# A change to a kernel

A Trainium2 kernel in Tile. Each change is traced through the code before it is run; then its result is given, and at the end why.

## The inputs

From the reference program:

~~~python
kernel_name = 'mk_xattn_ffn_d2_seqx_r4_e4d80d'
~~~

The reference program's inputs, by name, type and shape:

~~~text
x: float32 [2, 1024, 256]
ctx_768: float32 [2, 77, 192]
mask_BxS2_bk0: bool [2, 77]
L0_xattn_Wq: float32 [256, 256]
L0_xattn_bq: float32 [256]
L0_xattn_Wk: float32 [192, 256]
L0_xattn_bk: float32 [256]
L0_xattn_Wv: float32 [192, 256]
L0_xattn_bv: float32 [256]
L0_xattn_Wo: float32 [256, 256]
L0_xattn_bo: float32 [256]
L0_ffn_W1: float32 [1024, 256]
L0_ffn_b1: float32 [1024]
L0_ffn_W2: float32 [256, 1024]
L0_ffn_b2: float32 [256]
L1_xattn_ln_x_g: float32 [192]
L1_xattn_ln_x_b: float32 [192]
L1_xattn_ln_l_g: float32 [256]
L1_xattn_ln_l_b: float32 [256]
L1_xattn_qn_g: float32 [64]
L1_xattn_kn_g: float32 [64]
L1_xattn_Wq: float32 [256, 256]
L1_xattn_Wkv: float32 [512, 192]
L1_xattn_Wlkv: float32 [512, 256]
L1_xattn_Wo: float32 [256, 256]
L1_xattn_bo: float32 [256]
L1_ffn_gate_w: float32 [8, 256]
L1_ffn_gate_b: float32 [8]
L1_ffn_w1: float32 [8, 256, 1024]
L1_ffn_b1: float32 [8, 1024]
L1_ffn_w3: float32 [8, 256, 1024]
L1_ffn_b3: float32 [8, 1024]
L1_ffn_w2: float32 [8, 512, 256]
L1_ffn_b2: float32 [8, 256]
L1_ffn_sw1: float32 [256, 1024]
L1_ffn_sb1: float32 [1024]
L1_ffn_sw3: float32 [256, 1024]
L1_ffn_sb3: float32 [1024]
L1_ffn_sw2: float32 [512, 256]
L1_ffn_sb2: float32 [256]
~~~

## The kernel

This version passes the check below. Parts that the changes do not touch are left out, as marked.

~~~python
from contextlib import ExitStack
import concourse.bass as bass
import concourse.tile as tile
from concourse import mybir
from concourse._compat import with_exitstack
from concourse.bass import ts
from concourse.masks import make_identity
FP = mybir.dt.float32
BF = mybir.dt.bfloat16
U8 = mybir.dt.uint8
U32 = mybir.dt.uint32
I32 = mybir.dt.int32
AF = mybir.ActivationFunctionType
ALU = mybir.AluOpType
AX = mybir.AxisListType
PSUM = bass.MemoryType.PSUM
P = 128
B, S, D = 2, 1024, 256
NT = B * S // P
TB = S // P
KV, DC = 77, 192
HC = DC // 2
H0 = 8
H1, DH1 = 4, 64
HID = 1024
NE, I = 8, 512
NX = NE + 1
IC = I // P
NK = S + KV
REG = B * S
NS = 2 * B * S // P + NE - 1
RT = NE * REG + NE * P
W = D + 1 + NE
LN_EPS = 1e-5
Q_EPS = 1e-5
RMS_EPS = 1e-8
QB = 127.0
ALPHA, LIMIT = 1.702, 7.0
MAGIC = 12582912.0
FLT_MAX = 3.4028234663852886e38
C_BQ, C_BK, C_LG, C_LB, C_XG, C_XB, C_QG, C_KG = 0, 2, 4, 6, 8, 10, 12, 13
C_B1 = 14
C_B3 = C_B1 + 8
C_BV = C_B3 + 8
C_N = C_BV + 2
R_BO, R_BV, R_B1, R_B2, R_LBO, R_GB = 0, 256, 512, 1536, 1792, 2048
R_QG = R_GB + NE
R_KG = R_QG + 64
R_N = R_KG + 64
@with_exitstack
def tile_kernel(ctx: ExitStack, tc: tile.TileContext, a, out):
    nc = tc.nc
    const = ctx.enter_context(tc.tile_pool(name="const", bufs=1))
    small = ctx.enter_context(tc.tile_pool(name="small", bufs=2))
    dram = ctx.enter_context(tc.tile_pool(name="dram", bufs=1, space=bass.MemoryType.DRAM))
    esr = ctx.enter_context(ExitStack())
    rpool = esr.enter_context(tc.tile_pool(name="rows", bufs=1))
    esw = ctx.enter_context(ExitStack())
    first1 = esw.enter_context(tc.tile_pool(name="p0w", bufs=1))
    def load(name, shape, src, eng=None, pool=None):
        t = (pool or first1).tile(shape, FP, name=name, tag=name)
        (eng or nc.sync).dma_start(t, src)
        return t
    def chunks(name, p):
        return a[name].rearrange("(c p) e -> p c e", p=p)
# ... lines 66 to 69 left out
    xs = const.tile([P, NT, D], FP, name="xs", tag="xs")
    x = [xs[:, t, :] for t in range(NT)]
    def load_tokens(g):
        nc.sync.dma_start(
            xs[:, 4 * g : 4 * g + 4, :], a["x"][ts(g, 4 * P), :].rearrange("(t p) d -> p t d", p=P)
        )
# ... lines 76 to 86 left out
    ident = const.tile([P, P], FP, name="ident", tag="ident")
    make_identity(nc, ident)
    ones = const.tile([P, P], FP, name="ones", tag="ones")
    nc.gpsimd.memset(ones, 1.0)
    eps = const.tile([P, 1], FP, name="eps", tag="eps")
    nc.gpsimd.memset(eps, LN_EPS)
    xd = dram.tile([RT, W], FP, name="xd")
    spare_i = const.tile([P, 1], I32, name="spare_i", tag="spare_i")
    nc.gpsimd.iota(spare_i, pattern=[[0, 1]], base=B * S, channel_multiplier=1)
    empty = const.tile([P, 1, W], FP, name="empty", tag="empty")
    nc.gpsimd.memset(empty, 0.0)
    nc.gpsimd.tensor_copy(empty[:, 0, D : D + 1], spare_i)
    def ln_stats(srcs, n, p=P):
        mv = small.tile([P, TB, 2], FP, name="mv", tag="mv")
        rstd = small.tile([P, TB], FP, name="rstd", tag="rstd")
        for i in range(n):
            st = small.tile([P, 6], FP, name="st", tag="st", bufs=4)
            nc.vector.bn_stats(st[:p], srcs[i])
            nc.vector.bn_aggr(mv[:p, i, :], st[:p])
        nc.scalar.activation(rstd[:p, :n], mv[:p, :n, 1], AF.Sqrt, bias=eps[:p])
        nc.vector.reciprocal(rstd[:p, :n], rstd[:p, :n])
        return mv, rstd
    def ln_apply(dst, src, mv, rstd, i, p=P):
        nc.vector.tensor_scalar(
            dst, src, mv[:p, i, 0:1], rstd[:p, i : i + 1], ALU.subtract, ALU.mult
        )
    with ExitStack() as es:
        one = es.enter_context(tc.tile_pool(name="p0c", bufs=1, reuse_waits="tile"))
        pool = es.enter_context(tc.tile_pool(name="p0", bufs=2, reuse_waits="tile"))
        ps_x = es.enter_context(tc.tile_pool(name="ps_x0", bufs=1, space=PSUM))
        ps_t = es.enter_context(tc.tile_pool(name="ps_t0", bufs=2, space=PSUM))
        ps_h = es.enter_context(tc.tile_pool(name="ps_h0", bufs=2, space=PSUM))
        ps_o = es.enter_context(tc.tile_pool(name="ps_o0", bufs=1, space=PSUM))
        magic = one.tile([P, 1], FP, name="magic")
        nc.gpsimd.memset(magic, MAGIC)
        nomagic = one.tile([P, 1], FP, name="nomagic")
        nc.gpsimd.memset(nomagic, -MAGIC)
        NC = B * KV
        kvT = {}
        v0 = one.tile([KV, B, D], FP, name="v0")
        mT = one.tile([P, 2, NC], FP, name="mT")
        qb = one.tile([KV, B], FP, name="qb")
        def context_side(name, w, at):
            kvT[name] = one.tile([P, 2, NC], FP, name=name)
            for ec in range(2):
                pk = ps_t.tile([P, 512], FP, name="pk", tag="t")
                for c in range(2):
                    nc.tensor.matmul(
                        pk[:, :NC], w[:, c, ts(ec, P)], ctxT[:, c, :], start=(c == 0), stop=(c == 1)
                    )
                nc.scalar.activation(
                    kvT[name][:, ec, :], pk[:, :NC], AF.Identity, bias=cols[:, at + ec : at + ec + 1]
                )
        def keys():
            context_side("kT0", wk, C_BK)
            kT = kvT["kT0"]
            for dc in range(2):
                pk = ps_t.tile([P, 512], FP, name="pm", tag="t")
# ... lines 145 to 149 left out
            pk = ps_x.tile([P, 512], FP, name="pqb", tag="x")
# ... lines 151 to 160 left out
        def values_folded():
            context_side("vT0", wv, C_BV)
            for b in range(B):
                pv = ps_o.tile([P, D], FP, name="pv", tag="o")
                for c in range(2):
                    nc.tensor.matmul(
                        pv[:KV], kvT["vT0"][:, c, ts(b, KV)], wo[:, c, :], start=(c == 0), stop=(c == 1)
                    )
                nc.vector.tensor_tensor(v0[:, b, :], pv[:KV], bo0, ALU.add)
        scale = float(1.0 / (D // H0) ** 0.5)
        G = NT // 4
        stats, xnTs, ps = {}, {}, {}
        def measured(g):
            stats[g] = ln_stats(x[4 * g : 4 * g + 4], 4)
        def turned_tokens(g):
            mv, rstd = stats.pop(g)
            xnT = pool.tile([P, 2, 512], FP, name="xnT")
            for pair in range(2):
                pt = ps_t.tile([P, 2, 2, P], FP, name="pt", tag="t")
                for k in range(2):
                    i = 2 * pair + k
                    y = pool.tile([P, D], FP, name="y0")
# ... lines 183 to 187 left out
        def softmax(g):
            b, xnT = g // 2, xnTs.pop(g)
            s2 = ps_h.tile([P, 2, 512], FP, name="s", tag="h")
# ... lines 191 to 194 left out
            sT = pool.tile([KV, 512], FP, name="sT")
# ... lines 196 to 199 left out
            nm = small.tile([P, 4], FP, name="nm0")
            nc.vector.tensor_reduce(nm, s, AX.X, ALU.max, negate=True)
            nc.vector.tensor_scalar_mul(nm, nm, scale)
            p = pool.tile([P, 4, KV], FP, name="p", bufs=3)
            den = small.tile([P, 4], FP, name="den", bufs=3)
# ... lines 205 to 215 left out
        mv1 = one.tile([P, NT, 2], FP, name="mv1")
        rstd1 = one.tile([P, NT], FP, name="rstd1")
        xn = one.tile([P, NT, D], FP, name="xn1")
        ax = one.tile([P, NT], FP, name="ax")
        qx = one.tile([P, NT], FP, name="qx")
        def output(g):
            b, (p, den) = g // 2, ps.pop(g)
            pp = ps_x.tile([P, 512], FP, name="pp", tag="x")
            for k in range(4):
                nc.tensor.transpose(pp[:KV, ts(k, P)], p[:, k, :], ident)
            pT = pool.tile([KV, 512], FP, name="pT")
            nc.scalar.copy(pT, pp[:KV])
            for k in range(4):
                t = 4 * g + k
                py = ps_o.tile([P, D], FP, name="py", tag="o")
                nc.tensor.matmul(py, pT[:, ts(k, P)], v0[:, b, :], start=True, stop=True)
                nc.vector.scalar_tensor_tensor(
                    x[t], py, den[:, k : k + 1], x[t], ALU.mult, ALU.add
                )
                st = small.tile([P, 6], FP, name="st", tag="st", bufs=4)
                nc.vector.bn_stats(st, x[t])
                nc.vector.bn_aggr(mv1[:, t, :], st)
                nc.vector.tensor_scalar(xn[:, t, :], x[t], mv1[:, t, 0:1], None, ALU.subtract)
            gs = slice(4 * g, 4 * g + 4)
            nc.vector.tensor_reduce(ax[:, gs], xn[:, gs, :], AX.X, ALU.max, apply_absolute_value=True)
        def magnitude(name, w, n, m):
            wt = one.tile([P, n, m], BF, name=f"{name}_b")
            tot = one.tile([P, 1], FP, name=f"{name}_tot")
            nc.scalar.activation(wt, w, AF.Abs, accum_out=tot)
            pw = ps_o.tile([P, D], FP, name="pw", tag="o")
            nc.tensor.matmul(pw[:, :1], ones, tot, start=True, stop=True)
            ws = one.tile([P, 1], FP, name=f"{name}_s")
            nc.vector.tensor_scalar(ws, pw[:, :1], 1.0 / (P * n * m), Q_EPS, ALU.mult, ALU.max)
            inv = one.tile([P, 1], FP, name=f"{name}_inv")
            nc.vector.reciprocal(inv, ws)
            return wt, ws, inv
        def ternary(w, wt, inv):
            nc.scalar.activation(w, w, AF.Identity, bias=magic, scale=inv)
            nc.vector.tensor_scalar(w, w, MAGIC + 1.0, MAGIC - 1.0, ALU.min, ALU.max)
            nc.scalar.activation(wt, w, AF.Identity, bias=nomagic)
        def pieces(dst, src, rem, n):
            for j in range(n):
                nc.vector.tensor_copy(dst(j), src)
                if j < n - 1:
                    nc.vector.tensor_tensor(rem, src, dst(j), ALU.subtract)
                    src = rem
        NJ = 3
        b9 = one.tile([NJ * NJ, HID], BF, name="b9")
        def bias_pieces():
            bp = one.tile([P, NJ, HID // P], BF, name="bp")
            brem = one.tile([P, HID // P], FP, name="brem")
            pieces(lambda j: bp[:, j, :], bcol, brem, NJ)
            bp_d = dram.tile([NJ, HID], BF, name="bp_d")
            nc.gpsimd.dma_start(bp_d.rearrange("j (p n) -> p j n", p=P), bp)
            for i in range(NJ):
                nc.gpsimd.dma_start(b9[NJ * i : NJ * i + NJ, :], bp_d)
        def scales(b):
            bs = slice(b * TB, (b + 1) * TB)
            am, q, rs = ax[:, bs], qx[:, bs], rstd1[:, bs]
            nc.scalar.activation(rs, mv1[:, bs, 1], AF.Sqrt, bias=eps)
            nc.vector.reciprocal(rs, rs)
            nc.vector.tensor_tensor(am, am, rs, ALU.mult)
            nc.vector.tensor_scalar(am, am, Q_EPS, 1.0 / QB, ALU.max, ALU.mult)
            nc.vector.reciprocal(q, am)
            nc.vector.tensor_tensor(q, q, rs, ALU.mult)
            nc.vector.tensor_scalar(am, am, ws1, None, ALU.mult)
            r = one.tile([P, TB], FP, name="r")
            nc.vector.reciprocal(r, am)
            r3 = one.tile([P, NJ, TB], BF, name="r3")
            pieces(lambda j: r3[:, j, :], r, r, NJ)
            r9 = one.tile([P, TB, NJ, NJ], FP, name="r9")
            for i in range(NJ):
                nc.vector.tensor_copy(
                    r9[:, :, i, :], r3[:, i, :].unsqueeze(2).to_broadcast([P, TB, NJ])
                )
            rT = one.tile([NJ * NJ, TB * P], BF, name="rT", bufs=2)
            for g in range(2):
                pr = ps_t.tile([P, 512], FP, name="pr", tag="t")
# ... lines 294 to 299 left out
        def first(t, rT):
            nc.gpsimd.tensor_tensor(x[t], x[t], rows[:, :D], ALU.add)
            xq = pool.tile([P, D], FP, name="xq")
            nc.vector.tensor_scalar(xq, xn[:, t, :], qx[:, t : t + 1], MAGIC, ALU.mult, ALU.add)
            pt = ps_x.tile([P, 512], FP, name="ptx", tag="x")
            for c in range(2):
                nc.tensor.transpose(pt[:, ts(c, P)], xq[:, ts(c, P)], ident)
            xqT = pool.tile([P, 2, P], BF, name="xqT")
# ... lines 308 to 310 left out
            ph = ps_h.tile([P, 2, 512], FP, name="ph", tag="h")
            for n in range(2):
                nc.tensor.matmul(
                    ph[:, n, :], rT[:, ts(t % TB, P)], b9[:, ts(n, 512)], start=True, stop=False
                )
                for c in range(2):
# ... lines 317 to 320 left out
        def middle(t, ph):
            h = pool.tile([P, HID], FP, name="h", bufs=3)
# ... lines 323 to 325 left out
            if t == 1:
                fill = nc.sync.dma_start(
                    xd.rearrange("(n p) w -> p n w", p=P), empty.to_broadcast([P, RT // P, W])
                )
                tc.add_manual_dep(
# ... lines 331 to 336 left out
        def requantised(h):
            ah = small.tile([P, 2], FP, name="ah", bufs=4)
            nc.vector.tensor_reduce(ah[:, 0:1], h, AX.X, ALU.max, apply_absolute_value=True)
            nc.vector.tensor_scalar(ah[:, 0:1], ah[:, 0:1], Q_EPS, 1.0 / QB, ALU.max, ALU.mult)
            nc.vector.reciprocal(ah[:, 1:2], ah[:, 0:1])
            nc.vector.tensor_scalar(ah[:, 0:1], ah[:, 0:1], ws2, None, ALU.mult)
            nc.scalar.activation(h, h, AF.Identity, bias=magic, scale=ah[:, 1:2])
            return h, ah
        def second(t, hq, ah):
            hqT = pool.tile([P, 8, P], BF, name="hqT")
            for half in range(2):
                pt = ps_t.tile([P, 4, P], FP, name="pth", tag="t")
# ... lines 349 to 355 left out
            py = ps_o.tile([P, D], FP, name="py1", tag="o")
# ... lines 357 to 366 left out
        w1, ws1, inv1 = magnitude("w1", wf[0], 2, HID)
        softmax(1)
        output(0)
        for g in (2, 3):
            measured(g)
        ternary(wf[0], w1, inv1)
        output(1)
        bias_pieces()
        w2, ws2, inv2 = magnitude("w2", wf[1], 8, D)
        turned_tokens(2)
        rTs = {0: scales(0)}
        softmax(2)
        ternary(wf[1], w2, inv2)
        turned_tokens(3)
        softmax(3)
        rest = {1: lambda: output(2), 3: lambda: output(3), 5: lambda: rTs.update({1: scales(1)})}
        phs, hs, qs2 = {}, {}, {}
        for n in range(NT + 3):
            if n < NT:
                phs[n] = first(n, rTs[n // TB])
            if 0 <= n - 1 < NT:
                hs[n - 1] = middle(n - 1, phs.pop(n - 1))
            if 0 <= n - 2 < NT:
                qs2[n - 2] = requantised(hs.pop(n - 2))
            if n >= 3:
                second(n - 3, *qs2.pop(n - 3))
            if n in rest:
                rest[n]()
    esw.close()
    ess = ctx.enter_context(ExitStack())
    shw = ess.enter_context(tc.tile_pool(name="p3w", bufs=1, reuse_waits="tile"))
    HS = S // 2
    G = 2
    QW = 512
    LOW = -1e30
    LIM = 36.0
    with ExitStack() as es:
        one = es.enter_context(tc.tile_pool(name="p2c", bufs=1, reuse_waits="tile"))
        ps_s = es.enter_context(tc.tile_pool(name="ps_s2", bufs=3, space=PSUM))
        ps_m = es.enter_context(tc.tile_pool(name="ps_m2", bufs=1, space=PSUM))
        ps_v = es.enter_context(tc.tile_pool(name="ps_v2", bufs=1, space=PSUM))
        def weight(name, p, m):
            t = one.tile([p, 2, m], FP, name=f"s_{name}")
            nc.sync.dma_start(t, a[name].rearrange("(c p) e -> p c e", p=p))
            return t
        ctx_sb = one.tile([KV, B, DC], FP, name="ctx_sb")
        nc.sync.dma_start(ctx_sb, a["ctx"].rearrange("b k d -> k b d"))
        wkv = weight("L1_xattn_WkvT", HC, 2 * D)
        wq1 = weight("L1_xattn_WqT", P, D)
        wlkv = weight("L1_xattn_WlkvT", P, 2 * D)
        wo1 = weight("L1_xattn_WoT", P, D)
        mask8 = one.tile([P, B * KV], U8, name="mask8")
        nc.gpsimd.dma_start(mask8, a["mask"].partition_broadcast(P))
        mask8c = one.tile([KV, B], U8, name="mask8c")
        nc.gpsimd.dma_start(mask8c, a["mask"].rearrange("(b k) -> k b", b=B))
        sw1 = shw.tile([P, 2, 2 * I], FP, name="sw1")
        nc.sync.dma_start(sw1, a["moe_s1"])
        sw3 = shw.tile([P, 2, 2 * I], FP, name="sw3")
        nc.sync.dma_start(sw3, a["moe_s3"])
        sw2 = shw.tile([P, 4, D], FP, name="sw2")
        nc.sync.dma_start(sw2, a["moe_s2"])
        gw = shw.tile([P, 2, NE], FP, name="gw")
        nc.sync.dma_start(gw, a["gate_wT"].rearrange("(c p) e -> p c e", p=P))
        maskb = one.tile([P, B, KV], FP, name="maskb")
        nc.vector.tensor_copy(maskb.rearrange("p b k -> p (b k)"), mask8)
        nc.vector.tensor_scalar(maskb, maskb, -1.0, -LOW, ALU.add, ALU.mult)
        maskc = one.tile([KV, B], FP, name="maskc")
        nc.vector.tensor_copy(maskc, mask8c)
        nc.vector.tensor_scalar(maskc, maskc, -1.0, -LOW, ALU.add, ALU.mult)
        qg = one.tile([P, 1], FP, name="qg")
        nc.vector.tensor_scalar_mul(qg, cols[:, C_QG : C_QG + 1], float(DH1**-0.5))
        kg = cols[:, C_KG : C_KG + 1]
        eps2 = one.tile([P, 1], FP, name="eps2")
        nc.gpsimd.memset(eps2, LN_EPS * LN_EPS)
        gains = one.tile([P, DH1], FP, name="gains")
        nc.vector.tensor_tensor(
            gains,
            rows[:, R_QG - R_B2 : R_QG - R_B2 + DH1],
            rows[:, R_KG - R_B2 : R_KG - R_B2 + DH1],
            ALU.mult,
        )
        nc.scalar.activation(gains, gains, AF.Abs, scale=float(DH1**-0.5))
        qT = [one.tile([P, H1, S], FP, name=f"qT1_{b}") for b in range(B)]
        kT = [one.tile([P, H1, HS], FP, name=f"kT1_{b}") for b in range(B)]
        kTc = [one.tile([P, 2, KV], FP, name=f"kTc_{b}") for b in range(B)]
        v = [one.tile([P, TB + 1, D], FP, name=f"v1_{b}") for b in range(B)]
        ssq = one.tile([P, NT, 2, 2, H1], FP, name="ssq")
        inv = one.tile([P, NT, 2, H1], FP, name="inv")
        cssq = one.tile([KV, B, 2, H1], FP, name="cssq")
        bound = one.tile([P, 1], FP, name="bound")
        boundc = one.tile([KV, B], FP, name="boundc")
        flag = one.tile([1, 1], I32, name="flag")
        rden_d = dram.tile([B * TB // G * 2, G, G * P], FP, name="rden_d")
        def rms_inverse(dst, ss):
            nc.scalar.activation(dst, ss, AF.Sqrt)
            nc.vector.tensor_scalar(dst, dst, float(DH1**-0.5), RMS_EPS, ALU.mult, ALU.max)
            nc.vector.reciprocal(dst, dst)
        esp = es.enter_context(ExitStack())
        prep = esp.enter_context(tc.tile_pool(name="p2p", bufs=2, reuse_waits="tile"))
        def context(b):
            cmv, crstd = ln_stats([ctx_sb[:, b, :]], 1, KV)
            cx = prep.tile([KV, DC], FP, name="cx")
            ln_apply(cx, ctx_sb[:, b, :], cmv, crstd, 0, KV)
            pc = ps_m.tile([P, 512], FP, name="pc", tag="m")
            cxT = prep.tile([HC, 2, KV], FP, name="cxT")
# ... lines 472 to 482 left out
            pkv = ps_v.tile([P, 512], FP, name="pkv", tag="v")
            for c in range(2):
                nc.tensor.matmul(pkv[:KV], cxT[:, c, :], wkv[:, c, :], start=(c == 0), stop=(c == 1))
            ck = prep.tile([KV, H1, DH1], FP, name="ck")
            nc.scalar.copy(ck.rearrange("p h d -> p (h d)"), pkv[:KV, :D])
            nc.vector.tensor_copy(v[b][:KV, TB, :], pkv[:KV, D:])
            csq = prep.tile([KV, 2, H1, DH1], FP, name="csq")
            nc.scalar.activation(csq[:, 0], ck, AF.Square)
            nc.gpsimd.tensor_tensor(
                csq[:, 1], csq[:, 0], gains[:KV].unsqueeze(1).to_broadcast([KV, H1, DH1]), ALU.mult
            )
            nc.vector.tensor_reduce(cssq[:, b], csq, AX.X, ALU.add)
            ci = small.tile([KV, H1], FP, name="ci")
            rms_inverse(ci, cssq[:, b, 0])
            nc.vector.tensor_tensor(ck, ck, ci.unsqueeze(2).to_broadcast([KV, H1, DH1]), ALU.mult)
            for _ in range(2):
                nc.vector.tensor_tensor(cssq[:, b, 1], cssq[:, b, 1], ci, ALU.mult)
            pck = ps_m.tile([P, 512], FP, name="pck", tag="m")
# ... lines 501 to 504 left out
            nc.vector.tensor_scalar(
                kTc[b].rearrange("p h k -> p (h k)"), pck[:, : 2 * KV], kg, None, ALU.mult
            )
        def latents(b):
            mv = small.tile([P, TB, 2], FP, name="mvl")
            r2 = small.tile([P, TB], FP, name="r2")
            for i in range(TB):
                st = small.tile([P, 6], FP, name="st", tag="st", bufs=4)
                nc.vector.bn_stats(st, x[b * TB + i])
                nc.vector.bn_aggr(mv[:, i, :], st)
            nc.scalar.activation(r2, mv[:, :, 1], AF.Sqrt, bias=eps2, scale=1.0 + LN_EPS)
            nc.vector.reciprocal(r2, r2)
            return mv, r2
        def normed_T(b, i, mv, r2):
            y = prep.tile([P, D], FP, name="y")
            ln_apply(y, x[b * TB + i], mv, r2, i)
            pt = ps_s.tile([P, 2, 512], FP, name="pt2", tag="s")
            for c in range(2):
                nc.tensor.transpose(pt[:, 0, ts(c, P)], y[:, ts(c, P)], ident)
            lnT = prep.tile([P, 2, P], FP, name="lnT")
# ... lines 525 to 533 left out
        def projected(b, i, lnT):
            pp = ps_s.tile([P, 2, 512], FP, name="pp2", tag="s")
# ... lines 536 to 539 left out
            qk = prep.tile([P, 2, H1, DH1], FP, name="qk", bufs=4)
            nc.scalar.copy(qk.rearrange("p n h d -> p n (h d)"), pp[:, :, :D])
            nc.vector.tensor_copy(v[b][:, i, :], pp[:, 1, D:])
            sq = prep.tile([P, 2, 2 * H1, DH1], FP, name="sq")
            nc.scalar.activation(sq[:, 0], qk.rearrange("p n h d -> p (n h) d"), AF.Square)
            nc.gpsimd.tensor_tensor(
                sq[:, 1], sq[:, 0], gains.unsqueeze(1).to_broadcast([P, 2 * H1, DH1]), ALU.mult
            )
            t = b * TB + i
# ... lines 549 to 553 left out
        def query_T(b, i, qk, kk):
            t = b * TB + i
            nc.gpsimd.tensor_tensor(
                kk[:, :, i % 4, i // 4, :],
                qk[:, 1],
                inv[:, t, 1].unsqueeze(2).to_broadcast([P, H1, DH1]),
                ALU.mult,
            )
            two = prep.tile([P, H1, 2, DH1], FP, name="two")
            nc.vector.tensor_tensor(
                two,
                qk[:, 0].unsqueeze(2).to_broadcast([P, H1, 2, DH1]),
                inv[:, t, 0].unsqueeze(2).unsqueeze(3).to_broadcast([P, H1, 2, DH1]),
                ALU.mult,
            )
            pt = ps_s.tile([P, 2, 512], FP, name="pt3", tag="s")
            for h in range(H1):
                nc.tensor.transpose(pt[:, 0, ts(h, P)], two[:, h].rearrange("p n d -> p (n d)"), ident)
            nc.scalar.activation(
                qT[b][:, :, ts(i, P)], pt[:, 0].rearrange("p (h t) -> p h t", h=H1), AF.Copy, scale=qg
            )
        def keys_T(b, h, kk):
            kh = kk[:, h]
            pt = ps_m.tile([P, 512], FP, name="pt4", tag="m")
            for i in range(4):
                nc.tensor.transpose(pt[:, ts(i, P)], kh[:, i].rearrange("p n d -> p (n d)"), ident)
            nc.vector.tensor_scalar(kT[b][:, h, :], pt, kg, None, ALU.mult)
        def bounded():
            w = prep.tile([P, NT, 2, H1], FP, name="w", bufs=1)
            nc.vector.tensor_tensor(w, ssq[:, :, 1], inv, ALU.mult)
            nc.vector.tensor_tensor(w, w, inv, ALU.mult)
            most = prep.tile([P, 2], FP, name="most", bufs=1)
            nc.vector.tensor_reduce(most, w.rearrange("p t n h -> p n t h"), AX.XY, ALU.max)
            mostc = prep.tile([KV, 1], FP, name="mostc", bufs=1)
            nc.vector.tensor_reduce(mostc, cssq[:, :, 1], AX.XY, ALU.max)
            nc.vector.tensor_tensor(most[:KV, 1:2], most[:KV, 1:2], mostc, ALU.max)
            pm = ps_m.tile([P, 512], FP, name="pmost", tag="m")
            for n in range(2):
                nc.tensor.matmul(pm[:1, ts(n, P)], most[:, n : n + 1], ident, start=True, stop=True)
            two = prep.tile([1, 4], FP, name="mosts", bufs=1)
            nc.vector.tensor_reduce(
                two[:, :2], pm[:1, : 2 * P].rearrange("p (n k) -> p n k", n=2), AX.X, ALU.max
            )
            nc.vector.tensor_tensor(two[:, 2:3], two[:, 0:1], two[:, 1:2], ALU.mult)
            nc.vector.tensor_scalar(flag, two[:, 2:3], LIM * LIM, None, ALU.is_le)
            nc.scalar.activation(two[:, 3:4], two[:, 2:3], AF.Sqrt)
            nc.tensor.matmul(pm[:, 2 * P : 2 * P + 1], ones[:1], two[:, 3:4], start=True, stop=True)
            nc.vector.tensor_scalar_mul(bound, pm[:, 2 * P : 2 * P + 1], -1.0)
            nc.vector.tensor_tensor(boundc, maskc, bound[:KV].to_broadcast([KV, B]), ALU.add)
        lat = [latents(b) for b in range(B)]
        order = [(b, i) for b in range(B) for i in range(TB)]
        kks = [prep.tile([P, H1, 4, 2, DH1], FP, name=f"kk{b}", bufs=1) for b in range(B)]
# ... lines 606 to 608 left out
        for n in range(len(order) + 2):
# ... lines 610 to 616 left out
            if n >= 2:
                b, i = order[n - 2]
                query_T(b, i, qks.pop(n - 2), kks[b])
                if b == 1 and i in (1, 2, 3, 4):
                    keys_T(0, i - 1, kks[0])
        for h in range(H1):
            keys_T(1, h, kks[1])
        for t in range(NT):
            nc.gpsimd.tensor_tensor(x[t], x[t], rows[:, R_LBO - R_B2 : R_LBO - R_B2 + D], ALU.add)
        esp.close()
        E = mybir.EngineType
        in_order = {E.PE, E.DVE, E.Activation}
        def by_bound():
            with ExitStack() as es:
                work = es.enter_context(tc.tile_pool(name="p2w", bufs=2, reuse_waits="tile"))
# ... lines 632 to 634 left out
                RUN = 3
                state, oTs, todo = {}, {}, []
                def scores(u, n, hh):
                    b, g, c = units[u]
                    s = ps_s.tile([P, 2, 512], FP, name="s2", tag="s")
                    for r in range(2):
                        rs = slice(DH1 * r, DH1 * r + DH1)
                        if n < 4:
                            keys, h, k = kT[b][rs, 2 * c + hh, ts(n, P)], 2 * c + hh, P
                        else:
                            keys, h, k = kTc[b][rs, c, :], 2 * c + r, KV
                        nc.tensor.matmul(s[:k, r, :], keys, qT[b][rs, h, ts(g, QW)], start=True, stop=True)
                    return s
                def exponentials(u, n, hh, s):
                    b = units[u][0]
                    q = state[u]
                    p = work.tile([P, 2, 512], FP, name="p2", bufs=8)
# ... lines 652 to 665 left out
                def values(u, n):
                    b, g, c = units[u]
                    q = state[u]
                    if n == 0:
                        q["po"] = ps_v.tile([P, 512], FP, name="po2", tag="v")
                    for r in range(2 if n < 4 else 1):
                        for hh in range(2):
                            k, m = (P, 4 * r + n) if n < 4 else (KV, TB)
                            p = q["p"][n, hh][:, r] if n < 4 else q["p"][n, None][:KV, hh]
                            nc.tensor.matmul(
                                q["po"][ts(hh, DH1)],
                                v[b][:k, m, ts(2 * c + hh, DH1)],
                                p,
                                start=(n == 0 and r == 0),
                                stop=(n == 4),
                            )
                def sums(u):
                    q = state[u]
                    pm = ps_m.tile([P, 512], FP, name="pden", tag="m")
                    for hh in range(2):
                        nc.tensor.matmul(
                            pm[ts(hh, DH1)], ones[:, :DH1], q["acc"][hh][:, 0], start=True, stop=True
                        )
                    q["pm"] = pm
                def kept(u):
                    b, g, c = units[u]
                    if c == 0:
                        oTs[b, g] = work.tile([P, 2, QW], FP, name="oT2")
                    nc.scalar.copy(oTs[b, g][:, c], state[u]["po"])
                def divided(u):
                    b, g, c = units[u]
                    rb = work.tile([P, QW], FP, name="rb")
                    nc.vector.reciprocal(rb, state[u]["pm"])
                    oT = oTs[b, g]
                    nc.vector.tensor_tensor(oT[:, c], oT[:, c], rb, ALU.mult)
                    del state[u]
                    if c == 1:
                        todo.extend((b, g, i) for i in range(QW // P))
                def project(b, g, i):
                    pm = ps_m.tile([P, 512], FP, name="py2", tag="m")
                    for c in range(2):
                        nc.tensor.matmul(
                            pm[:, :D], oTs[b, g][:, c, ts(i, P)], wo1[:, c, :], start=(c == 0), stop=(c == 1)
                        )
                    t = b * TB + g * (QW // P) + i
                    nc.vector.tensor_tensor(x[t], pm[:, :D], x[t], ALU.add)
                steps = [(u, *o) for u in range(len(units)) for o in of]
                runs = [steps[i : i + RUN] for i in range(0, len(steps), RUN)]
                parts = {0: (0,), 1: (1, 2), 2: (3, 4)}
                for r in range(len(runs) + 1):
                    made = []
                    if r < len(runs):
                        for u, n, hh in runs[r]:
                            if (n, hh) == (0, 0):
                                state[u] = dict(
                                    p={},
                                    acc=[work.tile([P, 2, 512], FP, name=f"acc{k}") for k in range(2)],
                                )
                            made.append((u, n, hh, scores(u, n, hh)))
                    for m in made:
                        exponentials(*m)
                    w = r - 1
                    if w >= 0:
                        u, part = w // 3, w % 3
                        for n in parts[part]:
                            values(u, n)
                        if part == 2:
                            kept(u)
                        if part == 0 and u > 0:
                            sums(u - 1)
                            divided(u - 1)
                        elif todo:
                            project(*todo.pop(0))
                            if part == 2 and todo:
                                project(*todo.pop(0))
                u = len(units) - 1
                sums(u)
                divided(u)
                while todo:
                    project(*todo.pop(0))
        def by_row():
            with ExitStack() as es:
                work = es.enter_context(tc.tile_pool(name="p2v", bufs=2, reuse_waits="tile"))
                es.enter_context(tc.manual_schedule(engines=in_order))
                def context_scores(b, i):
                    pm = ps_m.tile([P, 512], FP, name="pcs", tag="m")
                    for h in range(H1):
                        rs = slice(DH1 * (h % 2), DH1 * (h % 2) + DH1)
                        nc.tensor.matmul(
                            pm[:, ts(h, KV)], qT[b][rs, h, ts(i, P)], kTc[b][rs, h // 2, :], start=True, stop=True
                        )
                    sc = work.tile([P, H1, KV], FP, name="sc", bufs=2 * G)
                    nc.vector.tensor_tensor(
                        sc,
                        pm[:, : H1 * KV].rearrange("p (h k) -> p h k", h=H1),
                        maskb[:, b, :].unsqueeze(1).to_broadcast([P, H1, KV]),
                        ALU.add,
                    )
                    nmc = small.tile([P, H1], FP, name="nmc", bufs=2 * G)
                    nc.vector.tensor_reduce(nmc, sc, AX.X, ALU.max, negate=True)
                    return sc, nmc
                def scores(b, i, h):
                    s = ps_s.tile([P, 2, 512], FP, name="s2", tag="s")
                    for n in range(2):
                        for r in range(2):
                            rs = slice(DH1 * r, DH1 * r + DH1)
                            nc.tensor.matmul(
                                s[:, r, ts(n, HS // 2)],
                                qT[b][rs, h, ts(i, P)],
                                kT[b][rs, h, ts(n, HS // 2)],
                                start=True,
                                stop=True,
                            )
                    return s
                def largest(b, i, h, s, nmc):
                    nm0 = small.tile([P, 1], FP, name="nm0a", bufs=4)
                    nc.vector.tensor_reduce(nm0, s, AX.XY, ALU.max, negate=True)
                    nm = small.tile([P, 1], FP, name="nm", bufs=4)
                    nc.vector.tensor_tensor(nm, nm0, nmc[:, h : h + 1], ALU.min)
                    return nm
                def exponentials(b, i, h, s, sc, nm, pc, dens, j):
                    p = work.tile([P, 2, 512], FP, name="p2", bufs=3)
                    nc.scalar.activation(p, s, AF.Exp, bias=nm, accum_out=dens[:, j : j + 1])
                    nc.scalar.activation(pc[:, j, :], sc[:, h, :], AF.Exp, bias=nm)
                    return s, p
                def turned(s, p):
                    for n in (4, 5, 6, 7, 0, 1, 2, 3):
                        nc.tensor.transpose(s[:, n // 4, ts(n % 4, P)], p[:, n // 4, ts(n % 4, P)], ident)
                def kept(s, pT, k, n, copy):
                    copy(pT[:, 4 * n : 4 * n + 4, ts(k, P)], s[:, n].rearrange("p (n t) -> p n t", n=4))
                def turned_context(pc, pT):
                    pm = ps_m.tile([P, 512], FP, name="pct", tag="m")
                    for j in range(2 * G):
                        nc.tensor.transpose(pm[:KV, ts(j, P)], pc[:, j, :], ident)
                    nc.vector.tensor_copy(
                        pT[:KV, :, TB, :], pm[:KV].rearrange("p (g n t) -> p n g t", g=G, n=2)
                    )
                def denominators(u, pc, dens):
                    dc = small.tile([P, 2 * G], FP, name="dc")
# ... lines 805 to 807 left out
                    rb = work.tile([P, G * P], FP, name="rb")
                    if u == N // U - 1:
                        pm = ps_m.tile([P, 512], FP, name="prb", tag="m")
                        for k in range(G):
                            for hh in range(2):
                                nc.tensor.matmul(
                                    pm[ts(hh, DH1), ts(k, P)],
                                    dens[:, 2 * k + hh : 2 * k + hh + 1].to_broadcast([P, DH1]),
                                    ident,
                                    start=True,
                                    stop=True,
                                )
                        nc.scalar.copy(rb, pm[:, : G * P])
                        return rb
                    for hh in range(2):
# ... lines 823 to 826 left out
                    for hh in range(2):
                        nc.sync.dma_start(rb[ts(hh, DH1)], rden_d[u, hh].partition_broadcast(DH1))
                    return rb
                def values(b, c, pT, po, blocks):
                    for n in blocks:
                        k = P if n < TB else KV
                        for hh in range(2):
                            nc.tensor.matmul(
                                po[ts(hh, DH1), : G * P],
                                v[b][:k, n, ts(2 * c + hh, DH1)],
                                pT[:k, hh, n, :],
                                start=(n == 0),
                                stop=(n == TB),
                            )
                def project(b, g, oT, i):
                    pm = ps_m.tile([P, 512], FP, name="py2", tag="m")
                    for c in range(2):
                        nc.tensor.matmul(
                            pm[:, :D], oT[:, c, ts(i, P)], wo1[:, c, :], start=(c == 0), stop=(c == 1)
                        )
                    t = b * TB + g * G + i
                    nc.vector.tensor_tensor(x[t], pm[:, :D], x[t], ALU.add)
                steps = [
                    (b, g, c, k, hh)
# ... lines 851 to 856 left out
                U = 2 * G
                N = len(steps)
# ... lines 859 to 861 left out
                for n in range(N + 4 + 2 * U):
# ... lines 863 to 871 left out
                    if n < N:
# ... lines 873 to 877 left out
                        if j == 0:
                            unit[n // U] = dict(
                                pc=work.tile([P, U, KV], FP, name="pc2"),
                                dens=small.tile([P, U], FP, name="dens", bufs=3),
                                pT=work.tile([P, 2, TB + 1, G * P], FP, name="pT2"),
                            )
                        q = unit[n // U]
                        s = scores(b, i, h)
                        sc, nmc = ctxs[b, i]
                        nm = largest(b, i, h, s, nmc)
                        now = (b, i, h, s, sc, nm, q["pc"], q["dens"], j)
                        if n % 2 == 1:
                            if n == 1:
# ... lines 891 to 900 left out
                    if 0 <= w and w // U in unit:
# ... lines 902 to 904 left out
                        if j == 1:
                            q["po"] = ps_v.tile([P, 512], FP, name="po2", tag="v")
                        if j in parts:
                            values(b_, c_, q["pT"], q["po"], parts[j])
                        if j == U - 1:
                            if c_ == 0:
                                oTs[b_, g_] = work.tile([P, 2, G * P], FP, name="oT2")
# ... lines 912 to 922 left out
    with ExitStack() as es:
        one = es.enter_context(tc.tile_pool(name="p3c", bufs=1, reuse_waits="tile"))
        tiles_p = es.enter_context(tc.tile_pool(name="p3", bufs=2, reuse_waits="tile"))
        whole = es.enter_context(tc.tile_pool(name="p3s", bufs=1, reuse_waits="tile"))
        esc = es.enter_context(ExitStack())
        pool = esc.enter_context(tc.tile_pool(name="p3r", bufs=2, reuse_waits="tile"))
        own = esc.enter_context(tc.tile_pool(name="p3o", bufs=1, reuse_waits="tile"))
        ps_h = es.enter_context(tc.tile_pool(name="ps_h3", bufs=5, space=PSUM, reuse_waits="tile"))
        ps_t = es.enter_context(tc.tile_pool(name="ps_t3", bufs=1, space=PSUM, reuse_waits="tile"))
        ps_o = es.enter_context(tc.tile_pool(name="ps_o3", bufs=2, space=PSUM, reuse_waits="tile"))
        gb = own.tile([P, NE], FP, name="gb")
        nc.sync.dma_start(gb, a["rows"][R_GB : R_GB + NE].partition_broadcast(P))
        b2 = one.tile([P, NX * D], FP, name="b2")
        nc.sync.dma_start(b2, a["moe_b2"].partition_broadcast(P))
        rank = own.tile([P, NE], FP, name="rank")
        region = own.tile([P, NE], FP, name="region")
# ... lines 939 to 941 left out
        thr = own.tile([P, NT], FP, name="thr")
        for k in range(NT):
            nc.gpsimd.memset(thr[:, k : k + 1], float(k * P))
        sidx_i = own.tile([P, NS], I32, name="sidx_i")
        nc.gpsimd.iota(sidx_i, pattern=[[1, NS]], base=0, channel_multiplier=0)
        sidx = own.tile([P, NS], FP, name="sidx")
        nc.vector.tensor_copy(sidx, sidx_i)
        names_i = own.tile([P, NE], I32, name="names_i")
        nc.gpsimd.iota(names_i, pattern=[[1, NE]], base=0, channel_multiplier=0)
        names = own.tile([P, NE], FP, name="names")
        nc.vector.tensor_copy(names, names_i)
        before = own.tile([P, P], FP, name="before")
# ... lines 954 to 962 left out
        again = own.tile([P, NE, TB], FP, name="again")
        nc.gpsimd.memset(again, 1.0)
        nc.gpsimd.memset(again[:, :, 0:1], 0.0)
        comb = own.tile([P, NT, NE], FP, name="comb")
        xn = own.tile([P, NT, W], FP, name="xn3")
        number = own.tile([P, NT], I32, name="number")
        nc.gpsimd.iota(number, pattern=[[P, NT]], base=0, channel_multiplier=1)
        nc.gpsimd.tensor_copy(xn[:, :, D], number)
        xnT = whole.tile([P, 2, B * S], FP, name="xnT3")
        sel = [own.tile([P, NT, NE], FP, name=f"sel{k}") for k in range(2)]
        rk = own.tile([P, NT, NE], FP, name="rk")
        to_x = own.tile([P, NT, 2], U32, name="to_x")
        def wide(ap, n=TB):
            return ap.unsqueeze(2).to_broadcast([P, n, NE])
        def across(ap, n=TB):
            return ap.unsqueeze(1).to_broadcast([P, n, NE])
        scatters = []
        base = None
        def normalised(b):
            mv, rstd = ln_stats(x[b * TB : (b + 1) * TB], TB)
            for j in range(TB // 2):
                pt = ps_h.tile([P, 2, 2, P], FP, name="pt4", tag="h")
                for k in range(2):
                    i = 2 * j + k
                    t = b * TB + i
                    ln_apply(xn[:, t, :D], x[t], mv, rstd, i)
                    for c in range(2):
                        nc.tensor.transpose(pt[:, c, k, :], xn[:, t, ts(c, P)], ident)
                o = b * S + j * 2 * P
                nc.scalar.copy(xnT[:, :, o : o + 2 * P], pt.rearrange("p c k t -> p c (k t)"))
        def routed(b, base):
            bs = slice(b * TB, (b + 1) * TB)
            pl = ps_o.tile([P, TB, NE], FP, name="pl", tag="o")
            for i in range(TB):
# ... lines 997 to 1004 left out
            sc = pool.tile([P, TB, NE], FP, name="sc")
            red = small.tile([P, TB], FP, name="red")
            nc.vector.tensor_reduce(red, pl, AX.X, ALU.max)
            nc.vector.tensor_tensor(sc, pl, wide(red), ALU.subtract)
            nc.scalar.activation(sc, sc, AF.Exp)
            nc.vector.tensor_reduce(red, sc, AX.X, ALU.add)
            nc.vector.reciprocal(red, red)
            nc.vector.tensor_tensor(sc, sc, wide(red), ALU.mult)
            bi = pool.tile([P, TB, NE], FP, name="bi")
            nc.vector.tensor_tensor(bi, sc, across(gb), ALU.add)
            for k in range(2):
                oh = sel[k][:, bs, :]
# ... lines 1017 to 1023 left out
            both = pool.tile([P, TB, NE], FP, name="both")
            nc.vector.tensor_tensor(both, sel[0][:, bs, :], sel[1][:, bs, :], ALU.add)
            cb = comb[:, bs, :]
            nc.vector.tensor_tensor(cb, sc, both, ALU.mult)
            nc.gpsimd.tensor_copy(xn[:, bs, D + 1 :], cb)
            pr = ps_o.tile([P, 2, TB, NE], FP, name="pr", tag="o")
            nc.tensor.matmul(pr[:, 0], before, both, start=True, stop=True)
            nc.tensor.matmul(pr[:, 1], ones, both, start=True, stop=True)
            raw = pool.tile([P, NE, TB], FP, name="raw")
            nc.vector.tensor_copy(raw, pr[:, 1].rearrange("p i e -> p e i"))
            cnt = raw
            if base is not None:
                cnt = pool.tile([P, NE, TB], FP, name="cnt")
                nc.vector.tensor_copy(cnt, raw)
                nc.vector.tensor_tensor(cnt[:, :, 0], cnt[:, :, 0], base, ALU.add)
            run = pool.tile([P, NE, TB], FP, name="run")
# ... lines 1040 to 1047 left out
            base = small.tile([P, NE], FP, name="base")
# ... lines 1049 to 1053 left out
            at = pool.tile([P, TB, NE], FP, name="at")
            nc.vector.tensor_tensor(at, rk[:, bs, :], across(region), ALU.add)
            posf = small.tile([P, TB, 2], FP, name="posf")
            for k in range(2):
                mine = pool.tile([P, TB, NE], FP, name="mine")
# ... lines 1059 to 1074 left out
        def shared_hidden(blk, ic, hT):
            def side(half, name):
                f = half * 4 + ic
                p1 = ps_h.tile([P, 512], FP, name=f"p1{name}", tag="h")
                p3 = ps_h.tile([P, 512], FP, name=f"p3{name}", tag="h")
# ... lines 1080 to 1084 left out
                u = whole.tile([P, 512], FP, name=f"u{name}", tag=f"u{name}", bufs=2)
# ... lines 1086 to 1092 left out
            sg = whole.tile([P, 512], FP, name="sg")
# ... lines 1094 to 1099 left out
        def shared_out(blk, hT):
            for k in range(4):
                t = blk * 4 + k
                nc.vector.tensor_tensor(x[t], x[t], b2[:, NE * D :], ALU.add)
                py = ps_o.tile([P, D], FP, name="py3", tag="o")
                for ic in range(4):
                    nc.tensor.matmul(py, hT[:, ic, ts(k, P)], sw2[:, ic, :], start=(ic == 0), stop=(ic == 3))
                nc.vector.tensor_tensor(x[t], py, x[t], ALU.add)
                firsts.append(nc.sync.dma_start(out[ts(t, P), :], x[t]))
        def hidden(blk, behind=None, ics=range(4), hT=None):
            if hT is None:
                hT = whole.tile([P, 4, 512], FP, name="hTs", bufs=2)
            for ic in ics:
                shared_hidden(blk, ic, hT)
                if ic == 0 and behind is not None:
                    shared_out(*behind)
            return blk, hT
# ... lines 1117 to 1122 left out
        over = pool.tile([P, NE, NT], FP, name="over")
        nc.vector.tensor_tensor(
            over,
            base.unsqueeze(2).to_broadcast([P, NE, NT]),
            thr.unsqueeze(1).to_broadcast([P, NE, NT]),
            ALU.is_gt,
        )
        tiles = own.tile([P, NE], FP, name="tiles")
        nc.vector.tensor_reduce(tiles, over, AX.X, ALU.add)
        upto = own.tile([P, NE], FP, name="upto")
        nc.vector.tensor_tensor_scan(upto, ones[:, :NE], tiles, 0.0, ALU.mult, ALU.add)
        past = one.tile([P, NS, NE], FP, name="past")
        nc.vector.tensor_tensor(
            past,
            sidx.unsqueeze(2).to_broadcast([P, NS, NE]),
            across(upto, NS),
            ALU.is_ge,
        )
        whose = own.tile([P, NS], FP, name="whose")
        nc.vector.tensor_reduce(whose, past, AX.X, ALU.add)
        nc.vector.tensor_tensor(past, past, across(tiles, NS), ALU.mult)
        start = own.tile([P, NS], FP, name="start")
# ... lines 1145 to 1149 left out
        table = one.tile([1, 3, NS], I32, name="table")
# ... lines 1151 to 1153 left out
        nc.vector.tensor_tensor(
            past, whose.unsqueeze(2).to_broadcast([P, NS, NE]), across(names, NS), ALU.is_equal
        )
        ew = a["moe_w"].rearrange("e n p f -> p (e n) f")
        bias = one.tile([P, NE * 4 * IC], FP, name="bias")
        nc.gpsimd.dma_start(bias, a["moe_b13"])
        def weights(s):
            e = nc.sync.value_load(table[0:1, 0, s : s + 1], min_val=0, max_val=NE - 1)
            ws = []
            for n in range(5):
                t = tiles_p.tile([P, 2 * I], FP, name=f"mw{n}", bufs=3)
                nc.sync.dma_start(t, ew[:, bass.ds(e * 5 + n, 1), :])
                ws.append(t)
            return ws[:4], ws[4]
        def fetched(s):
            r = nc.sync.value_load(table[0:1, 1, s : s + 1], min_val=0, max_val=RT - P)
            xg = tiles_p.tile([P, W], FP, name="xg", bufs=3)
            nc.sync.dma_start(xg, xd[bass.ds(r, P), :])
            return (xg, *(early.pop(s) if s in early else weights(s)))
# ... lines 1173 to 1178 left out
        def turned_rows(xg):
            pt = ps_t.tile([P, 2, P], FP, name="ptx3", tag="tx")
            for c in range(2):
                nc.tensor.transpose(pt[:, c, :], xg[:, ts(c, P)], ident)
            xgT = tiles_p.tile([P, 2, P], FP, name="xgT")
            nc.scalar.copy(xgT, pt)
            return xgT
        def product(xgT, w, name):
            pw = ps_h.tile([P, IC, P], FP, name=name, tag="h")
            for f in range(IC):
                for c in range(2):
                    nc.tensor.matmul(
                        pw[:, f, :],
                        w[:, c * I + f * P : c * I + (f + 1) * P],
                        xgT[:, c, :],
                        start=(c == 0),
                        stop=(c == 1),
                    )
            return pw
        def biased(pw, e, at, name):
            u = tiles_p.tile([P, IC, P], FP, name=name, bufs=1 if name == "u1l" else 2)
            by = bias[:, bass.ds(e * (4 * IC) + at, IC)]
            nc.vector.tensor_tensor(u, pw, by.unsqueeze(2).to_broadcast([P, IC, P]), ALU.add)
            return u
        adds = []
        def second(hT, w2, e, w, at):
            py = ps_o.tile([P, D], FP, name="pye", tag="o")
            for c in range(4):
                nc.tensor.matmul(py, hT[:, c, :], w2[:, ts(c, D)], start=(c == 0), stop=(c == 3))
            y = tiles_p.tile([P, D], FP, name="ye")
# ... lines 1209 to 1217 left out
            for other in adds[-1:] or firsts:
                tc.add_manual_dep(
# ... lines 1220 to 1225 left out
        E = mybir.EngineType
        es.enter_context(tc.manual_schedule(engines={E.SP, E.PE, E.DVE, E.Activation, E.Pool}))
        got = {}
        def run(start, stop):
# ... lines 1230 to 1233 left out
            for s in range(start, stop + 1):
                last = s == stop
                if s > start:
# ... lines 1237 to 1239 left out
                    h = tiles_p.tile([P, IC, P], FP, name="hs")
# ... lines 1241 to 1251 left out
                if not last:
                    sg = tiles_p.tile([P, IC, P], FP, name="sge", bufs=1)
# ... lines 1254 to 1257 left out
                    at = tiles_p.tile([P, 1], U32, name="at_y", bufs=4)
                    nc.vector.tensor_copy(at, xg[:, D : D + 1])
                    w = tiles_p.tile([P, 1], FP, name="w_y", bufs=4)
                    mine = tiles_p.tile([P, NE], FP, name="mine")
# ... lines 1262 to 1277 left out
def _layout(i):
# ... lines 1279 to 1281 left out
    def halves(w):
        return np.concatenate([w[..., 0::2], w[..., 1::2]], axis=-1)
    def experts(n):
        return np.concatenate([i[f"L1_ffn_{n}"], i[f"L1_ffn_s{n}"][None]], axis=0)
    cols = np.zeros((P, C_N), f32)
    def put(at, v, p=P):
        cols[:p, at : at + v.size // p] = v.reshape(-1, p).T
# ... lines 1289 to 1295 left out
    put(C_QG, np.tile(i["L1_xattn_qn_g"], 2))
    put(C_KG, np.tile(i["L1_xattn_kn_g"], 2))
# ... lines 1298 to 1314 left out
    def chunked(w):
        return w.reshape(-1, P, w.shape[-1]).swapaxes(0, 1)
# ... lines 1317 to 1347 left out
def kernel(**inputs):
# ... lines 1349 to 1352 left out
    for name, v in _layout(inputs).items():
        arrays[f"in_{name}_dram"] = v
        args[name] = nc.dram_tensor(
            f"in_{name}_dram", v.shape, mybir.dt.from_np(v.dtype), kind="ExternalInput"
        ).ap()
    out = nc.dram_tensor("out_0_dram", (B * S + P, D), FP, kind="ExternalOutput").ap()
# ... lines 1359 to 1363 left out
~~~

## The check

Each version is built for the chip and then run in the instruction-level simulator with its race detector on. The run must end, and the outputs must be finite and agree with the reference within bounds. A version can fail by a data race, a semaphore race, a deadlock, NaN or inf, wrong values, a read of memory that it has not written, or a refusal by the build. The simulator fills memory that was never written with NaN and refuses most reads of bytes that still belong to an earlier tile. Tile gives a tile its slot at its first write; tiles of one tag take their slots in the order in which the code first writes them, while other ready work may be reordered; a deadlock over slots is found when the kernel is built. The race detector takes semaphore waits and drains, with what follows from them, as order. Queue order serves between TensorE's matmuls and transposes, except in the row-tile case below; on another engine it does not order a compute instruction's write after an earlier compute instruction's read, whatever the distance. It also counts as data races, when nothing orders them, two engines on one PSUM bank and 32-partition quadrant, reads included; two matmuls from different row tiles of one tiling mode into one bank and quadrant; and two Pool instructions in which different Q7 cores both read or both write the same 16 partitions, the cores being counted from each operand's start partition. A wait on an engine's compute instruction covers its earlier compute instructions. Most reads of SBUF or PSUM bytes last written under another tensor's name are refused, padding included.

## Change 1, to the kernel above

~~~diff
--- before.py
+++ after.py
@@ -399,7 +399,7 @@
     G = 2
     QW = 512
     LOW = -1e30
-    LIM = 36.0
+    LIM = 1.0
     with ExitStack() as es:
         one = es.enter_context(tc.tile_pool(name="p2c", bufs=1, reuse_waits="tile"))
         ps_s = es.enter_context(tc.tile_pool(name="ps_s2", bufs=3, space=PSUM))
@@ -748,19 +748,25 @@
                 work = es.enter_context(tc.tile_pool(name="p2v", bufs=2, reuse_waits="tile"))
                 es.enter_context(tc.manual_schedule(engines=in_order))
                 def context_scores(b, i):
-                    pm = ps_m.tile([P, 512], FP, name="pcs", tag="m")
-                    for h in range(H1):
-                        rs = slice(DH1 * (h % 2), DH1 * (h % 2) + DH1)
-                        nc.tensor.matmul(
-                            pm[:, ts(h, KV)], qT[b][rs, h, ts(i, P)], kTc[b][rs, h // 2, :], start=True, stop=True
+                    pm = ps_s.tile([P, 2, 512], FP, name="pcs", tag="s")
+                    for c in range(2):
+                        for r in range(2):
+                            rs = slice(DH1 * r, DH1 * r + DH1)
+                            nc.tensor.matmul(
+                                pm[:, r, ts(c, KV)],
+                                qT[b][rs, 2 * c + r, ts(i, P)],
+                                kTc[b][rs, c, :],
+                                start=True,
+                                stop=True,
+                            )
+                    sc = work.tile([P, H1, KV], FP, name="sc", bufs=2 * G)
+                    for r in range(2):
+                        nc.vector.tensor_tensor(
+                            sc[:, r::2],
+                            pm[:, r, : 2 * KV].rearrange("p (c k) -> p c k", c=2),
+                            maskb[:, b, :].unsqueeze(1).to_broadcast([P, 2, KV]),
+                            ALU.add,
                         )
-                    sc = work.tile([P, H1, KV], FP, name="sc", bufs=2 * G)
-                    nc.vector.tensor_tensor(
-                        sc,
-                        pm[:, : H1 * KV].rearrange("p (h k) -> p h k", h=H1),
-                        maskb[:, b, :].unsqueeze(1).to_broadcast([P, H1, KV]),
-                        ALU.add,
-                    )
                     nmc = small.tile([P, H1], FP, name="nmc", bufs=2 * G)
                     nc.vector.tensor_reduce(nmc, sc, AX.X, ALU.max, negate=True)
                     return sc, nmc
~~~

### Trace

1. The diff, hunk by hunk.
- Hunk 1: `LIM = 36.0` becomes `LIM = 1.0`. It touches `flag`, written by `tensor_scalar(flag, two[:, 2:3], LIM * LIM, None, ALU.is_le)`.
- Hunk 2a: in `by_row.context_scores`, `pm` moves from `ps_m` (tag "m", bufs 1, one bank) to `ps_s` (tag "s", bufs 3, `[P, 2, 512]`, two banks). The four matmuls write `pm[:, r, ts(c, KV)]`.
- Hunk 2b: one `tensor_tensor` into `sc` becomes two, writing `sc[:, r::2]` from bank r. `sc`, `nmc` and their bufs are unchanged.

2. What does `LIM` select? `two[:, 2:3]` is the product of the largest gain-weighted squared norm of a normalised query and of a normalised key. With gains near 1, `gains` is about 64^-0.5 = 0.125, and a unit-rms head has a sum of squares of 64. Each factor is then about 8 and the product about 64. The comparison 64 <= 1296 gave flag 1; 64 <= 1 gives flag 0. The gain values and the branch on `flag` (within lines 912 to 922) are left out. The names suggest that flag 0 runs `by_row`. If so, all of `by_row` is now executed, not only the changed lines, and every matmul in it needs a trace.

3. The new context matmuls. Operands start at partition 0 for r=0 and 64 for r=1, with K=64. The Trainium skill, page "TensorE: Matmul & The Clock Gate", states that the row tile position follows the start partition of the operands, so these are two row tiles. With A and B the two banks of the slot:
- c=0, r=0: bank A, columns 0..76, head 0.
- c=0, r=1: bank B, columns 0..76, head 1.
- c=1, r=0: bank A, columns 77..153, head 2.
- c=1, r=1: bank B, columns 77..153, head 3.
Bank A receives only row tile 0 and bank B only row tile 64. Within this tile no bank sees two row tiles. The old code put both row tiles into one bank.

4. Values. The old code used rows `h % 2` and `kTc[b][rs, h // 2, :]`. With h = 2c + r this gives rows r and index c, which matches the new operands. All four matmuls have `start=True, stop=True`. The c=1 start clears the written-bits of the bank, and the Trainium skill, page "PSUM — Partial Sum Buffer", states that this clears bits and leaves data, so columns 0..76 survive.

5. The reads and `sc`. `pm[:, r, : 2 * KV]` covers columns 0..153, all written in step 3. `sc[:, 0::2]` is heads 0 and 2, fed by c=0 and c=1 of bank A. `sc[:, 1::2]` is heads 1 and 3 from bank B. Shapes are [128, 2, 77] on the output and both inputs. Only one input lies in PSUM, which VectorE allows. The two writes are disjoint, and `tensor_reduce(nmc, sc, ...)` follows both as a tracked read after write on one tile. All four heads are written before it.

6. Space and slots. The new tile has the shape of the other tag "s" tiles, so PSUM stays at 3×2 + 1 + 1 = 8 banks. Can the extra user of "s" close a cycle under `manual_schedule`? A score tile `s` lives from `scores` through `largest`, `exponentials`, `turned` and `kept`. `pcs` needs one of three slots and is released after two VectorE reads. If three `s` tiles were alive at the call, and the release of each needed a transpose later in the in-order TensorE queue, the build would find a deadlock. The call site and pipeline offsets (within lines 863 to 900) are left out, so the count of live tiles cannot be formed. The printed lines show no cycle.

7. `by_row.scores`, now executed. The loop runs (n,r) = (0,0), (0,1), (1,0), (1,1) and writes `s[:, r, ts(n, 256)]`. Bank r takes row tile r only, and both banks are filled over 512 columns. `largest` then reads both banks on VectorE. The Exp on ScalarE takes `bias=nm`, which descends from that reduction, so the two engines are ordered on those banks.

8. Slot reuse across tiles of tag "s". Both `pcs` and `s` map bank index r to row tile r, so a reused slot keeps the same row tile per bank. `turned` writes full 128-row transposes, a different tiling mode, after the Exp that produces `p`. A new tile's first write waits for the release of the earlier tile, which depends on its readers, and those readers waited on the earlier TensorE writes.

9. The other matmuls of `by_row`. `values` has operands from partition 0 (`v[b][:k, ...]`, `pT[:k, hh, n, :]`) and outputs `po[ts(hh, DH1), :256]`. These are column tiles on quadrants 0-1 and 2-3. `start=(n == 0)` fires once per hh, each on its own quadrants, so neither group clears the other's bits. n=8 uses k=77, matching `v[b][:KV, TB, :]` and `pT[:KV, :, TB, :]`. Key order: `kT` holds token tiles `i % 4` in columns and `i // 4` in the row half, so `s[:, r]` block j is tile 4r + j. `kept` places it at `pT[:, 4n + j]`, which matches `v[b][:, n]`. In `denominators`, `pm[ts(hh, DH1), ts(k, P)]` uses K=128 operands from partition 0 and independent single matmuls.

10. `turned_context`. `pc[:, j]` with j = 2k + hh goes to columns `ts(j, P)`. The view `(g n t) -> p n g t` puts hh on n and k on g, which agrees with `pT[:KV, hh, TB, k*128+t]`. `ps_m` loses one user, and its remaining tiles (`pct`, `prb`, `py2`) are still ordered by the release of the single slot.

11. Arithmetic. `nm = min(nm0, nmc)` is the negated maximum over latent and masked context scores. Masked entries are about -1e30 and their exponential is 0. The latent keys keep the denominator at 1 or more, so nothing overflows. This is the exact softmax, the same function the bounded path computes. The denominators' round trip through `rden_d` has its write left out (lines 823 to 826), as are the two `kept` copies (863 to 871), which may use two engines on different banks.

12. Weighing. The riskiest new access is the pair of row-tile matmuls in `context_scores`, closed by `pm[:, r, ts(c, KV)]`, which gives each row tile its own bank. No fault is certain in the printed lines. Two remain possible: a slot deadlock on tag "s" at build, which would come first, and a race in unprinted parts of `by_row` that may not have been executed before. Neither follows from printed code, so a pass is expected.

Verdict before the run: it passes the check (chance of passing: 66 in 100).

### Result

The version passed the check.

## Why change 1 passed

A near version failed with a data race:

~~~text
PsumBankConflict: PSUM bank conflict (core 0): PE WRITE(pcs_2948) and the earlier PE WRITE(pcs_2948) both use PSUM bank 6, partitions 0-31, and nothing orders them: the earlier instruction is PE instruction #942 and engine PE is only synchronized with PE instructions through #941. PSUM collision: two Tensor Engine matmuls from different row tiles (stationary operands at SBUF partitions 0 and 64, tiling mode 64x128) write the same PSUM bank quadrant (partitions 0-127 and 0-127) without ordering. The PE array runs different row tiles of one tiling mode concurrently; on trn2 this is NRT error 1004 (PSUM_COLLISION) at 4 or more fp32 columns per matmul and silently wrong sums at 1-2 columns.
[cut]
~~~

From that version to this one:

~~~diff
--- before.py
+++ after.py
@@ -749,17 +749,23 @@
                 es.enter_context(tc.manual_schedule(engines=in_order))
                 def context_scores(b, i):
-                    pm = ps_m.tile([P, 512], FP, name="pcs", tag="m")
-                    for h in range(H1):
-                        rs = slice(DH1 * (h % 2), DH1 * (h % 2) + DH1)
-                        nc.tensor.matmul(
-                            pm[:, ts(h, KV)], qT[b][rs, h, ts(i, P)], kTc[b][rs, h // 2, :], start=True, stop=True
+                    pm = ps_s.tile([P, 2, 512], FP, name="pcs", tag="s")
+                    for c in range(2):
+                        for r in range(2):
+                            rs = slice(DH1 * r, DH1 * r + DH1)
+                            nc.tensor.matmul(
+                                pm[:, r, ts(c, KV)],
+                                qT[b][rs, 2 * c + r, ts(i, P)],
+                                kTc[b][rs, c, :],
+                                start=True,
+                                stop=True,
+                            )
+                    sc = work.tile([P, H1, KV], FP, name="sc", bufs=2 * G)
+                    for r in range(2):
+                        nc.vector.tensor_tensor(
+                            sc[:, r::2],
+                            pm[:, r, : 2 * KV].rearrange("p (c k) -> p c k", c=2),
+                            maskb[:, b, :].unsqueeze(1).to_broadcast([P, 2, KV]),
+                            ALU.add,
                         )
-                    sc = work.tile([P, H1, KV], FP, name="sc", bufs=2 * G)
-                    nc.vector.tensor_tensor(
-                        sc,
-                        pm[:, : H1 * KV].rearrange("p (h k) -> p h k", h=H1),
-                        maskb[:, b, :].unsqueeze(1).to_broadcast([P, H1, KV]),
-                        ALU.add,
-                    )
                     nmc = small.tile([P, H1], FP, name="nmc", bufs=2 * G)
                     nc.vector.tensor_reduce(nmc, sc, AX.X, ALU.max, negate=True)
~~~

The weakest place is `context_scores` in `by_row`. Its matmuls take `rs = slice(DH1 * r, DH1 * r + DH1)`, so the stationary operands start at partitions 0 and 64: two row tiles. The line `pm[:, r, ts(c, KV)]`, on a `[P, 2, 512]` tile of tag "s", gives each row tile its own bank. Heads 0 and 2 fill columns 0..153 of bank r=0, and heads 1 and 3 fill the same columns of bank r=1. `sc[:, r::2]` restores the head order.

The near version kept `pm = ps_m.tile([P, 512], ...)` and wrote `pm[:, ts(h, KV)]`, alternating row tiles by `h % 2` inside one bank. The message names `pcs_2948`, bank 6, PE instruction #942 as the earlier write, #941 as the last one that PE is synchronized with, and operands at partitions 0 and 64; the pair is likely heads 0 and 1.

The rule: matmuls from different row tiles of one tiling mode may not write one bank and quadrant unordered, even at disjoint columns. The message states it for row tiles of one tiling mode without naming columns; the near version's columns `ts(h, KV)` are disjoint, and the Trainium skill, page "PSUM — Partial Sum Buffer", agrees.

The same lines stand in the passing kernel. There `LIM = 36.0` likely kept `by_row` from executing; the branch on `flag` is not printed. A chip run of this version: not run.

The trace in hindsight. The forecast was right. Step 3 decided it: one row tile per bank, against the old code's two in one bank, which is the near version's fault. One reason in step 11 is false: the latent keys alone do not keep the denominator at 1 or more. The key with the largest score, which may be a context key, gives the term 1, so the conclusion stands. Step 2 rested on guessed gain values and the unprinted branch on `flag`; the near version's failure on `pcs_2948` shows that `by_row` ran there, and its diff shows no `LIM` difference. Steps 6 and 11 rested on left-out lines. The pass settles both doubts of step 12: the build found no slot deadlock on tag "s", and the detector found no race in the unprinted parts of `by_row`.

To carry over. When a change alters a threshold that selects a runtime branch, trace the newly executed branch as new code. For unordered matmuls of one tiling mode whose operands start at different partitions (0 and 64), check that each row tile writes its own PSUM bank or quadrant, since disjoint columns of one bank do not separate them.
